# A change to a kernel

A Trainium2 kernel in raw Bass. Each change is traced through the code before it is run; then its result is given, and at the end why.

## The inputs

From the reference program:

~~~python
kernel_name = 'mk_lm_tower_d2_tok_ids768_r4_9f5092'
~~~

The reference program's inputs, by name, type and shape:

~~~text
x: int32 [16, 512]
L0_tok_W_emb: float32 [192, 50257]
L0_tok_W_pos: float32 [512, 192]
L0_attn_in_w: float32 [192, 768]
L0_attn_conv_w: float32 [384, 1, 4]
L0_attn_conv_b: float32 [384]
L0_attn_xproj_w: float32 [384, 129]
L0_attn_A_log: float32 [384, 64]
L0_attn_dt_bias: float32 [384]
L0_attn_D: float32 [384]
L0_attn_out_w: float32 [384, 192]
L0_ffn_router_w: float32 [192, 8]
L0_ffn_router_b: float32 [8]
L0_ffn_w1: float32 [8, 192, 512]
L0_ffn_w2: float32 [8, 192, 512]
L0_ffn_w3: float32 [8, 512, 192]
L1_attn_W_qkv: float32 [192, 576]
L1_attn_b_qkv: float32 [576]
L1_attn_W_out: float32 [192, 192]
L1_attn_b_out: float32 [192]
L1_ffn_gate_weight: float32 [8, 192]
L1_ffn_gate_bias: float32 [8]
L1_ffn_w1: float32 [8, 128, 192]
L1_ffn_w2: float32 [8, 192, 128]
L1_ffn_w3: float32 [8, 128, 192]
L1_ffn_sw1: float32 [128, 192]
L1_ffn_sw2: float32 [192, 128]
L1_ffn_sw3: float32 [128, 192]
~~~

## The kernel

This version passes the check below. Parts that the changes do not touch are left out, as marked.

~~~python
from contextlib import ExitStack
import numpy as np
import concourse.bass as bass
from concourse import mybir
F32 = mybir.dt.float32
BF16 = mybir.dt.bfloat16
I32 = mybir.dt.int32
U32 = mybir.dt.uint32
ALU = mybir.AluOpType
ACT = mybir.ActivationFunctionType
AX = mybir.AxisListType
P = 128
NB = 16
T = 512
# ... lines 15 to 20 stand in the diff
TAPS = 4
E = 8
# ... lines 23 to 27 left out
INTER = 128
# ... lines 29 to 36 left out
class Turn:
    def __init__(self, base, past):
        self.base, self.past = base, past
# ... lines 40 to 43 left out
class Signal:
    def __init__(self, sem, per):
        self.sem, self.per = sem, per
    def at(self, b, n):
        if isinstance(b, Turn):
            return b.base * self.per + (b.past * self.per + n)
        return b * self.per + n
PSLOTS = 3
def items_beside_experts(following):
    items = [("heads", c) for c in range(TC)]
    if following:
        items += [("values", half) for half in range(2)]
    items += [("heads_T", k) for k in range(KT)] + [("attended", half) for half in range(2)]
    rows = [("rows_T", k) for k in range(KT)]
    if following:
        group = HPG * TC
        scores = [("score", q) for q in range(HEADS * TC)]
        items += scores[0:11] + rows + scores[11:15] + [("gate", 0)] + scores[15:group + 4] + [("maxima", 0)]
        items += scores[group + 4:2 * group + 4] + [("maxima", 1)] + scores[2 * group + 4:]
    else:
        items += rows + [("gate", 0)]
    return items
def first_items():
    group = HPG * TC
    scores = [("score", q) for q in range(HEADS * TC)]
# ... lines 69 to 77 stand in the diff
def in_register(eng, value):
    return value if isinstance(value, int) else eng.to_reg(value)
PRODUCTS = ((0, 0), (0, 1), (1, 0), (1, 1), (0, 2), (2, 0))
def tower(nc, tok, emb, pos, in_w, conv_w, conv_b, xproj_w, xproj_dt, a_log, dt_bias, d_skip, out_w,
          router_w, router_b, w1, w2, w3, wq, wk, wv, bq, bk, bv, wo, bo,
          gate_w, gate_b, f1, f3, f2, out):
    ctx = ExitStack()
    with ctx:
# ... lines 86 to 89 left out
        def sig(name, per):
            return Signal(ctx.enter_context(nc.semaphore(name)), per)
# ... lines 92 to 98 left out
        sb = alloc(ctx)
        ident = sb("ident", [P, P])
# ... lines 101 to 104 left out
        before = sb("before", [P, E, E])
# ... lines 106 to 115 left out
        xn = sb("xn", [P, TC, D])
        xnT = sb("xnT", [KP, KT, T])
        scope1 = ExitStack()
        sb = alloc(scope1)
# ... lines 120 to 192 left out
        t_num = small[:, 512:512 + NT]
        t_cmp, t_a, t_b = wide(state[0]), wide(decay[0]), wide(decay[1])
# ... lines 195 to 211 stand in the diff
        w1_sb = sb("w1_sb", [KP, KT, E * HID])
        w2_sb = sb("w2_sb", [KP, KT, E * HID])
# ... lines 214 to 220 left out
        xt_hT = [sb(f"xt_hT{i}", [P, HT * P]) for i in range(2)]
        xt_y = [sb(f"xt_y{i}", [P, D]) for i in range(2)]
# ... lines 223 to 229 stand in the diff
        h_acc = [h, sb("h_acc1", [P, TC, D])]
        parts = [sb(f"parts{i}", [KP, 3, KT, T], BF16) for i in range(2)]
# ... lines 232 to 240 left out
        nm_T = sb("nm_T", [3 * HPG, T], BF16)
        identb = sb("identb", [P, P], BF16)
# ... lines 243 to 249 stand in the diff
        masked = sb("masked", [P, TC, E])
        cmp_gt = sb("cmp_gt", [P, TC, E, E])
# ... lines 252 to 259 left out
        psY = ps("psY", [P, M3, T])
        psW = ps("psW", [P, 3, T])
# ... lines 262 to 268 left out
        dve_set = sig("dve_set", 0)
        dve_set3 = sig("dve_set3", 0)
        act_set = sig("act_set", 0)
        class Norm:
            def __init__(self, name, layers, calls):
                self.step = sig(name + "_step", layers * (2 * TC + 2))
                self.rstd = sig(name + "_rstd", layers)
                self.up = sig(name + "_up", layers)
                self.xn = sig(name + "_xn", layers * TC)
                self.tr = sig(name + "_tr", calls * KT)
                self.T = sig(name + "_T", calls * KT)
        n1, n2, n3, n4 = Norm("n1", 1, 1), Norm("n2", 1, 1), Norm("n3", 1, 1), Norm("n4", 1, 1)
        idx_ready = sig("idx_ready", 1)
        gathered = sig("gathered", 16 * TC)
        h_ready = sig("h_ready", 1)
        x_mm = sig("x_mm", M3)
# ... lines 285 to 345 left out
        qkp = sig("qkp", 4)
# ... lines 347 to 373 left out
        fp1 = sig("fp1", E + 1)
        fp = sig("fp", E + 1)
# ... lines 376 to 398 left out
        def early(s, n):
# ... lines 400 to 406 stand in the diff
        def maximum_of(q):
# ... lines 408 to 410 left out
        def pieces_of(e, following):
            turns = ITEM_TURNS[following]
            j = sum(turns[:e])
            pieces = []
            for n in PIECES[turns[e]]:
                pieces.append(list(range(j, j + n)))
                j += n
            return pieces
        def in_turn(eng, stage):
            stage(0, 0, True, True)
            with eng.Fori(1, NB - 2, 2) as b:
                for half in range(2):
                    stage(Turn(b, half), 1 - half, False, True)
# ... lines 424 to 438 left out
        def drives_at(s):
            q, r = divmod(s + 5, 3)
# ... lines 441 to 456 left out
        def _(sp):
            def load(dst, src):
                sp.dma_start(dst, src).then_inc(loaded.sem, 16)
# ... lines 460 to 475 left out
            sp.dma_start(h_dram[LAST].rearrange("(c p) d -> p c d", p=P),
                         blank[:, 0:D].unsqueeze(1).to_broadcast([P, TC, D])).then_inc(filled.sem, 16)
            sp.dma_start(y_tok[LAST].rearrange("(c p) d -> p c d", p=P),
                         blank[:, 0:D].unsqueeze(1).to_broadcast([P, TC, D])).then_inc(filled.sem, 16)
# ... lines 480 to 484 left out
            def load_c(b, par, g):
# ... lines 486 to 488 left out
                sp.dma_start(c_ring[:, CG * (g % 2):CG * (g % 2 + 1), :],
                             c_dram[par, CG * g:CG * (g + 1), :].unsqueeze(0).to_broadcast([P, CG, T])
# ... lines 491 to 512 left out
            for w, dst in ((w1, w1_sb), (w2, w2_sb)):
                for k in range(KT):
                    sp.dma_start(dst[:, k, :].rearrange("p (e m) -> p e m", e=E),
# ... lines 516 to 519 left out
            def load3(dst, src):
                sp.dma_start(dst, src).then_inc(loaded3.sem, 16)
                n_loads3[0] += 1
            for e in range(E):
                row = sp.value_load(tail[0:1, e:e + 1], min_val=e * ROWS, max_val=e * ROWS + NB * T)
# ... lines 525 to 537 stand in the diff
                row = sp.value_load(table_r[0:1, bass.ds(s, 1)], min_val=0, max_val=E * ROWS)
                if not early(s, AHEAD):
# ... lines 540 to 553 left out
            def lay_out(b, par, which):
                sp.wait_ge(qk_step.sem, qk_step.at(b, 7 * which + 7))
                sp.dma_start(parts_dram[which].rearrange("r (k p) t -> p (r k) t", p=KP),
                             parts[which][:].rearrange("p r k t -> p (r k) t")).then_inc(parts_out.sem, 16)
                sp.wait_ge(parts_out.sem, parts_out.at(b, 16 * (which + 1)))
                dst, sent = ((qs[par], q_sent), (ks[par], k_sent))[which]
                for j, pair in enumerate(PRODUCTS):
                    sp.dma_start(dst[HD * j:HD * (j + 1), :, :],
                                 parts_dram[which, pair[which]].rearrange("(h d) t -> d h t", d=HD)).then_inc(sent.sem, 16)
# ... lines 563 to 575 left out
            sp.wait_ge(n3.xn.sem, TC)
# ... lines 577 to 609 left out
        def _(pool):
            pool.memset(ident[:], 0.0).then_inc(pool_set.sem, 1)
# ... lines 612 to 632 left out
            def rstd_of(norm, b, l):
                pool.wait_ge(norm.step.sem, norm.step.at(b, (2 * TC + 2) * (l + 1)))
                pool.tensor_tensor(rstd[:], vare[:], neg_half[:], ALU.pow).then_inc(norm.rstd.sem, 1)
            def rstd_from_moments(norm, b):
                after(pool, norm.step, b, 2 * TC + 1)
                pool.tensor_tensor(vare[:], mv[:, :, 1], eps[:], ALU.add).then_inc(norm.step.sem, 1)
                after(pool, norm.step, b, 2 * TC + 2)
                pool.tensor_tensor(rstd[:], vare[:], neg_half[:], ALU.pow).then_inc(norm.rstd.sem, 1)
            def number_rows(b):
                after(pool, numbered, b, 0)
                after(pool, x_saved, b, 0)
                pool.tensor_tensor(xr[:, :, D:D + 1].bitcast(I32), token_i[:].unsqueeze(2),
                                   no_number[:].unsqueeze(2).to_broadcast([P, TC, 1]), ALU.add).then_inc(numbered.sem, 1)
# ... lines 646 to 730 left out
            def turn(s, i, last):
                if last is None or last >= 2:
                    copy_numbers(s + 2, (i + 2) % AHEAD, (i + 2) // AHEAD)
                done = in_register(pool, xt_yc.at(s, 1))
                left = None if early(s, 1) else in_register(pool, xt_saved.at(s, 0))
                pool.wait_ge(pool_set.sem, POOL_SETS)
                pool.wait_ge(xt_num_c.sem, done)
                if left is not None:
                    pool.wait_ge(xt_saved.sem, left)
                pool.wait_ge(xt_yc.sem, done)
# ... lines 741 to 748 left out
            rstd_of(n3, 0, 0)
            def batch(b, par, first, following):
                if following:
                    rstd_of(n3, b + 1, 0)
                rstd_of(n4, b, 0)
# ... lines 754 to 765 left out
        def _(act):
            act.wait_ge(loaded.sem, ALL_LOADED)
            act.activation(a_neg[:], a_log_sb[:], ACT.Exp).then_inc(act_set.sem, 1)
            act.wait_ge(dve_set.sem, DVE_SETS)
            def copy_half(norm, b, call, k, dst, bank):
                act.wait_ge(norm.tr.sem, norm.tr.at(b, call * KT + k + 1))
                act.activation(dst[:, k, :], bank, ACT.Copy).then_inc(norm.T.sem, 1)
            def copy_transposed(norm, b, call, dst, banks):
                for k in range(KT):
                    copy_half(norm, b, call, k, dst, banks[k])
            def decays(b, par, v):
# ... lines 777 to 783 left out
            def drive(b, par, n, c):
# ... lines 785 to 788 left out
                if c < TC - 1:
                    act.activation(dT[n % DRIVES][:, c, :], uT[par][:, c, :], ACT.Copy,
                                   scale=bT[par][:, c, n:n + 1]).then_inc(driven_a.sem, 1)
                else:
                    act.activation(b_diag[n % DRIVES][:], ident[:], ACT.Copy,
                                   scale=bT[par][:, c, n:n + 1]).then_inc(driven_a.sem, 1)
            def prepare(b, par, s):
                if s in (45, 47):
                    copy_half(n1, b, 0, (s - 45) // 2, xnT, psP[0:KP, :])
# ... lines 798 to 823 left out
                elif s == 69:
                    after(act, c_mm, b, 1)
                    after(act, c_saved, b, 0)
                    act.activation(c_sb[:], psP[0:NS, :], ACT.Copy).then_inc(c_copied.sem, 1)
# ... lines 828 to 830 left out
                elif s == 71:
                    after(act, b_mm, b, 1)
                    after(act, diagonal, b - 1, 0)
                    act.activation(bT[par][:], psP[:, 0:TC * NS].rearrange("p (c n) -> p c n", c=TC),
                                   ACT.Copy).then_inc(bT_ready.sem, 1)
                elif s in (75, 78, 81):
                    m = (s - 75) // 3
                    after(act, dt_mm, b, m + 1)
                    act.activation(dt[par][:, m, :], psP[:], ACT.Copy).then_inc(dt_ready.sem, 1)
                elif s in (86, 88, 90):
# ... lines 841 to 843 left out
                    act.activation(uT[par][:, :, m * P:(m + 1) * P], psP[:].rearrange("p (c d) -> p c d", c=TC),
                                   ACT.Copy).then_inc(uT_ready.sem, 1)
            def finish(b, s):
                if s in (103, 105, 107):
# ... lines 848 to 850 left out
                    act.activation(gyT[:, m, :], psP[:], ACT.Copy).then_inc(gT_ready.sem, 1)
# ... lines 852 to 888 left out
            def tile_copy(s, i):
# ... lines 890 to 892 left out
                act.activation(xt_T[i][:], psY[0:KP, 0, 0:KT * P], ACT.Copy).then_inc(xt_c.sem, 1)
            def tile_tanh(s, i):
# ... lines 895 to 897 left out
                act.activation(xt_th[i][:], psW[:, 0, :] if i == 0 else psW[:, 2, :], ACT.Tanh, scale=0.5).then_inc(xt_tanh.sem, 1)
            def tile_result(s, i):
# ... lines 900 to 902 left out
                act.activation(xt_y[i][:], psY[:, 1 + i, 0:D], ACT.Copy).then_inc(xt_yc.sem, 1)
            def turn(s, i, last):
# ... lines 905 to 912 left out
                act.activation(xt_hT[i][:], psB[:], ACT.Copy).then_inc(xt_hc.sem, 1)
# ... lines 914 to 919 left out
            tile_result(NT - 1, 1)
            act.wait_ge(loaded3.sem, ALL_LOADED3)
            act.wait_ge(dve_set3.sem, DVE_SETS3)
            for k in range(KT):
                copy_half(n3, 0, 0, k, xqT, FRONT_BANKS[k])
            def copy_maxima(b, g, bank):
                act.wait_ge(nm_tr.sem, nm_tr.at(b, g + 1))
                if not (isinstance(b, int) and g == 0):
                    act.wait_ge(nm_out.sem, nm_out.at(b, 16 * g))
                act.activation(nm_T[:], bank[0:3 * HPG, 0:T // 2].bitcast(BF16), ACT.Copy).then_inc(nm_c.sem, 1)
            def take_item(b, par, items, j):
                kind, i = items[j]
                bank = ITEM_BANKS[j % 2]
                if kind == "maxima":
                    copy_maxima(b + 1, i, bank)
                elif kind == "heads_T":
                    act.wait_ge(heads_tr.sem, heads_tr.at(b, i + 1))
# ... lines 937 to 943 stand in the diff
                                   scale=0.5).then_inc(gate_tanh.sem, 1)
            def take_expert(b, par, e):
# ... lines 946 to 949 left out
                w = EXPERT_ORDER[e]
                for c in range(TC):
                    if c % 2 == 0:
                        act.wait_ge(fout.sem, fout.at(b, 2 * e + c // 2 + 1))
                    act.activation(y_e[e % 2][:, c, :], psY[:, 1 + c // 2, (c % 2) * D:(c % 2 + 1) * D], ACT.Copy,
                                   scale=cw[par][:, c, w:w + 1]).then_inc(fev.sem, 1)
            def tanh_expert(b, e):
                act.wait_ge(fp1.sem, fp1.at(b, e + 1))
                if e >= 3:
                    act.wait_ge(fsilu.sem, fsilu.at(b, e - 2))
                act.activation(th[:, e % 3, :], psW[:, e % 2, :], ACT.Tanh, scale=0.5).then_inc(ftanh.sem, 1)
            def batch(b, par, first, following):
                for i in range(HG * TC):
                    for r in range(HPG):
# ... lines 964 to 967 left out
                        act.activation(pT[i % PSLOTS][:, r, :], psW[:, q % 3, :], ACT.Exp).then_inc(pexp.sem, 1)
                    if i == 1:
                        copy_maxima(b, 2, psY[:, 2, :])
                    if i == 4 and following:
                        for k in range(KT):
# ... lines 973 to 986 stand in the diff
                    take_expert(b + -1, 1 - par, E)
            for j in range(len(FIRST_ITEMS)):
                take_item(-1, 1, FIRST_ITEMS, j)
# ... lines 990 to 997 left out
        def _(dve):
# ... lines 999 to 1007 left out
            dve.tensor_scalar(ident_neg[:], ident[:], -1.0, None, ALU.mult).then_inc(dve_set.sem, 1)
            dve.tensor_scalar(conv_wh[:], conv_w_sb[:], 0.5, None, ALU.mult).then_inc(dve_set.sem, 1)
            dve.tensor_scalar(conv_bh[:], conv_b_sb[:], 0.5, None, ALU.mult).then_inc(dve_set.sem, 1)
            for m in range(M3):
                dve.tensor_scalar(diag_d[:, m, :], ident[:], d_skip_sb[:, m:m + 1], None, ALU.mult).then_inc(dve_set.sem, 1)
                dve.tensor_copy(xproj_qr[:, m, :], xproj_q[:, m, :].to_broadcast([P, P])).then_inc(dve_set.sem, 1)
# ... lines 1014 to 1016 left out
            def layer_norm(norm, b, l, dst, src=h):
                moments(norm, b, l, src)
                normalise(norm, b, l, dst, src)
            def moments(norm, b, l, src):
                statistics(norm, b, l, src)
                aggregates(norm, b, l)
            def statistics(norm, b, l, src):
                for c in range(TC):
                    dve.bn_stats(stats[:, c, :], src[:, c, :]).then_inc(norm.step.sem, 1)
            def means(norm, b):
                dve.wait_ge(norm.step.sem, norm.step.at(b, TC))
                dve.tensor_copy(stat_count[:], stats[:, TC - 1, 0:1]).then_inc(norm.step.sem, 1)
                for c in range(TC):
                    dve.bn_aggr(mv[:, c, :], stats[:, c, :]).then_inc(norm.step.sem, 1)
            def normalise_from_psum(norm, b, dst, src):
# ... lines 1032 to 1034 left out
                for c in range(TC):
                    dve.scalar_tensor_tensor(out=dst[:, c, 0:D], in0=src[:, c, :], scalar=mv[:, c, 0:1],
                                             in1=psP[:, c:c + 1].to_broadcast([P, D]),
                                             op0=ALU.subtract, op1=ALU.mult).then_inc(norm.xn.sem, 1)
            def aggregates(norm, b, l):
                base = (2 * TC + 2) * l
                means(norm, b)
                dve.wait_ge(norm.step.sem, norm.step.at(b, base + 2 * TC + 1))
                dve.tensor_scalar(vare[:], mv[:, :, 1], EPS, None, ALU.add).then_inc(norm.step.sem, 1)
            def normalise(norm, b, l, dst, src):
                dve.wait_ge(norm.rstd.sem, norm.rstd.at(b, l + 1))
                for c in range(TC):
                    dve.tensor_scalar(dst[:, c, 0:D], src[:, c, :], mv[:, c, 0:1], rstd[:, c:c + 1],
                                      ALU.subtract, ALU.mult).then_inc(norm.xn.sem, 1)
# ... lines 1049 to 1135 left out
            def number(b):
                dve.wait_ge(ranked.sem, ranked.at(b, 1))
                dve.tensor_tensor(ahead[:], psP[:, P:P + TC * E].rearrange("p (c e) -> p c e", c=TC),
                                  count[:].unsqueeze(1).to_broadcast([P, TC, E]), ALU.add).then_inc(route.sem, 1)
# ... lines 1140 to 1161 left out
            step = [0]
            def tab_step(ins):
                step[0] += 1
                ins.then_inc(tab.sem, 1)
                dve.wait_ge(tab.sem, step[0])
# ... lines 1167 to 1224 left out
            dve.tensor_copy(identb[:], ident[:]).then_inc(dve_set3.sem, 1)
# ... lines 1226 to 1240 left out
            def split(b, which):
# ... lines 1242 to 1244 left out
                for k in range(KT):
                    dve.wait_ge(qkp.sem, qkp.at(b, 2 * which + k + 1))
# ... lines 1247 to 1250 left out
                dve.tensor_copy(parts[which][:, 0, :, :], qk_f[:]).then_inc(qk_step.sem, 1)
                dve.wait_ge(qk_step.sem, qk_step.at(b, base + 3))
                dve.tensor_tensor(qk_r[:], qk_f[:], parts[which][:, 0, :, :], ALU.subtract).then_inc(qk_step.sem, 1)
                dve.wait_ge(qk_step.sem, qk_step.at(b, base + 4))
                dve.tensor_copy(parts[which][:, 1, :, :], qk_r[:]).then_inc(qk_step.sem, 1)
                dve.wait_ge(qk_step.sem, qk_step.at(b, base + 5))
                dve.tensor_tensor(qk_f[:], qk_r[:], parts[which][:, 1, :, :], ALU.subtract).then_inc(qk_step.sem, 1)
                dve.wait_ge(qk_step.sem, qk_step.at(b, base + 6))
                dve.tensor_copy(parts[which][:, 2, :, :], qk_f[:]).then_inc(qk_step.sem, 1)
# ... lines 1260 to 1267 left out
            def take_values(b, half, bank):
                dve.wait_ge(vp.sem, vp.at(b, half + 1))
                for c in (2 * half, 2 * half + 1):
                    src = bank[:, (c % 2) * D:(c % 2 + 1) * D]
                    dve.tensor_tensor(vA[:, c, :, 0:HD], src.rearrange("p (h d) -> p h d", d=HD),
                                      bv_sb[:].rearrange("p (h d) -> p h d", d=HD), ALU.add).then_inc(v_ready.sem, 1)
            def take_attended(b, par, half, bank):
                h = h_acc[par]
                two = slice(2 * half, 2 * half + 2)
                dve.wait_ge(ao.sem, ao.at(b, half + 1))
                dve.tensor_tensor(h[:, two, :], h[:, two, :], bank[:, 0:2 * D].rearrange("p (c d) -> p c d", c=2),
                                  ALU.add).then_inc(resid3.sem, 1)
                dve.wait_ge(resid3.sem, resid3.at(b, half + 1))
                for c in (2 * half, 2 * half + 1):
                    dve.bn_stats(stats[:, c, :], h[:, c, :]).then_inc(n4.step.sem, 1)
# ... lines 1283 to 1290 left out
            def take_item(b, par, items, j, following):
                kind, i = items[j]
                bank = ITEM_BANKS[j % 2]
                if kind == "heads":
                    take_heads(b, i, bank)
                elif kind == "values":
                    take_values(b + 1, i, bank)
                elif kind == "attended":
                    take_attended(b, par, i, bank)
                elif kind == "score":
                    maximum(b + 1, i, bank)
                if (kind, i) == NORMALISE_AFTER[following] and not (isinstance(b, int) and b < 0):
                    normalise(n4, b, 0, xn, h_acc[par])
# ... lines 1304 to 1315 left out
            def enter(b, par):
                add_experts(b, h_in[par])
                moments(n3, b, 0, h_in[par])
                normalise(n3, b, 0, xn, h_in[par])
            def silu_expert(b, e):
# ... lines 1321 to 1323 left out
                dve.scalar_tensor_tensor(out=sl[:], in0=th[:, e % 3, :], scalar=1.0, in1=psW[:, e % 2, :],
                                         op0=ALU.add, op1=ALU.mult).then_inc(fsilu.sem, 1)
            def gate_expert(b, e):
                dve.wait_ge(fsilu.sem, fsilu.at(b, e + 1))
                dve.wait_ge(fp.sem, fp.at(b, e + 1))
                if e >= 2:
                    dve.wait_ge(fout.sem, fout.at(b, 2 * (e - 1)))
                h2 = psW[:, 2, :] if e % 2 == 0 else psY[:, 0, :]
                dve.scalar_tensor_tensor(out=hid[e % 2][:], in0=sl[:], scalar=0.5, in1=h2,
                                         op0=ALU.mult, op1=ALU.mult).then_inc(fhid.sem, 1)
            def batch(b, par, first, following):
# ... lines 1335 to 1337 left out
                if following:
# ... lines 1339 to 1342 left out
                dve.tensor_tensor(h_acc[par][:], h_in[par][:], bo_sb[:].unsqueeze(1).to_broadcast([P, TC, D]), ALU.add).then_inc(based.sem, 1)
                copy_group(0)
                if following:
                    split(b + 1, 0)
                copy_group(1)
                if following:
                    split(b + 1, 1)
# ... lines 1350 to 1365 stand in the diff
                def gate_step(ins):
# ... lines 1367 to 1369 left out
                def ranks(v, n):
                    vi = v.unsqueeze(3).to_broadcast([P, TC, n, n])
                    vj = v.unsqueeze(2).to_broadcast([P, TC, n, n])
# ... lines 1373 to 1376 left out
                    gate_step(dve.tensor_tensor(eq, eq, before[:, 0:n, 0:n].unsqueeze(1).to_broadcast([P, TC, n, n]), ALU.mult))
# ... lines 1378 to 1382 left out
                gate_step(dve.tensor_tensor(gate_v[:], gate_s[:], gate_b_sb[:].unsqueeze(1).to_broadcast([P, TC, E]), ALU.add))
# ... lines 1384 to 1386 left out
                gate_step(dve.tensor_tensor(pair(masked), pair(gate_v),
                                            group_v[:].unsqueeze(3).to_broadcast([P, TC, 4, 2]), ALU.add))
# ... lines 1389 to 1397 left out
            for which in range(2):
                split(0, which)
            for half in range(2):
                take_values(0, half, ITEM_BANKS[half])
            for j in range(len(FIRST_ITEMS)):
                take_item(-1, 1, FIRST_ITEMS, j, True)
# ... lines 1404 to 1409 left out
        def _(pe):
# ... lines 1411 to 1413 left out
            def transpose_half(norm, src, k, bank):
                for c in range(TC):
                    mm = pe.transpose(bank[:, c * P:(c + 1) * P], src[:, c, k * KP:(k + 1) * KP], ident[:])
                mm.then_inc(norm.tr.sem, 1)
            def transposes(norm, src, banks=(psW[0:KP, 0, :], psW[0:KP, 1, :])):
                for k in range(KT):
                    transpose_half(norm, src, k, banks[k])
            def logits(w, done, bank):
# ... lines 1422 to 1425 left out
                mm.then_inc(done, 1)
# ... lines 1427 to 1452 left out
            def prepare(b, par, s):
# ... lines 1454 to 1501 left out
                elif 72 <= s < 72 + 3 * M3 and (s - 72) % 3 < 2:
                    m, part = divmod(s - 72, 3)
# ... lines 1504 to 1510 left out
                    else:
                        pe.matmul(psP[:], ident[:], work_a[:, m, :], start=False, stop=False)
                        pe.matmul(psP[:], ident[:], relu_x[:, m, :], start=False, stop=True).then_inc(dt_mm.sem, 1)
# ... lines 1514 to 1601 left out
            def tile_transpose(s, i, more):
# ... lines 1603 to 1605 left out
                for k in range(KT):
                    mm = pe.transpose(psY[0:KP, 0, k * P:(k + 1) * P], xt_in[i][:, k * KP:(k + 1) * KP], ident[:])
                mm.then_inc(xt_tr.sem, 1)
            def tile_products(s, i):
# ... lines 1610 to 1613 left out
                h1, h2 = (psW[:, 0, :], psW[:, 1, :]) if i == 0 else (psW[:, 2, :], psC[:])
                for w, dst in ((w1_sb, h1), (w2_sb, h2)):
                    for k in range(KT):
                        mm = pe.matmul(dst, xt_T[i][:, k * P:(k + 1) * P], w[:, k, bass.ds(e * HID, HID)],
                                       start=(k == 0), stop=(k == KT - 1))
                mm.then_inc(xt_hp.sem, 1)
            def tile_out(s, i):
# ... lines 1621 to 1624 left out
                for t in range(HT):
                    mm = pe.matmul(psY[:, 1 + i, 0:D], xt_hT[i][:, t * P:(t + 1) * P], w3_sb[:, t, bass.ds(e * D, D)],
                                   start=(t == 0), stop=(t == HT - 1))
                mm.then_inc(xt_out.sem, 1)
            def turn(s, i, last):
# ... lines 1630 to 1636 left out
                for t in range(HT):
                    mm = pe.transpose(psB[:, t * P:(t + 1) * P], xt_hid[i % 2][:, t * P:(t + 1) * P], ident[:])
# ... lines 1639 to 1644 left out
            tile_turns(pe, turn, group)
            tile_out(NT - 1, 1)
# ... lines 1647 to 1669 stand in the diff
                pe.wait_ge(pool_set.sem, POOL_SETS)
                pe.wait_ge(mx.sem, split_up)
# ... lines 1672 to 1675 left out
            def wait_taken(b, kind, i):
# ... lines 1677 to 1684 left out
                elif kind == "score":
                    pe.wait_ge(mx.sem, mx.at(b + 1, maximum_of(i)))
                elif kind == "maxima":
                    pe.wait_ge(nm_c.sem, nm_c.at(b + 1, i + 1))
                elif kind == "rows_T":
                    pe.wait_ge(n4.T.sem, n4.T.at(b, i + 1))
                elif kind == "gate":
                    pe.wait_ge(gate_tanh.sem, gate_tanh.at(b, 1))
            def transpose_rows(src, k, bank):
                for c in range(TC):
                    mm = pe.transpose(bank[0:KP, c * P:(c + 1) * P], src[:, c, k * KP:(k + 1) * KP], ident[:])
                return mm
            def item(b, par, items, j):
# ... lines 1698 to 1701 left out
                if kind == "heads":
                    if i == 0:
                        pe.wait_ge(og_c.sem, og_c.at(b, HG))
                    for g in range(HG):
                        mm = pe.transpose(bank[:, g * P:(g + 1) * P], og[:, g, i * P:(i + 1) * P], ident[:])
# ... lines 1707 to 1709 left out
                elif kind == "heads_T":
                    if i == 0:
                        pe.wait_ge(a_norm.sem, a_norm.at(b, 2 * TC))
                    transpose_rows(xn, i, bank).then_inc(heads_tr.sem, 1)
                elif kind == "attended":
                    if i == 0:
                        pe.wait_ge(heads_T.sem, heads_T.at(b, KT))
                    for c in (2 * i, 2 * i + 1):
                        for k in range(KT):
                            mm = pe.matmul(bank[:, (c % 2) * D:(c % 2 + 1) * D], xnT[:, k, c * P:(c + 1) * P],
                                           wo_sb[:, k, :], start=(k == 0), stop=(k == KT - 1))
                    mm.then_inc(ao.sem, 1)
                elif kind == "score":
                    if i == 0:
                        laid_out(b + 1)
                    hd, c = divmod(i, TC)
                    pe.matmul(bank[:], qs[1 - par][0:96, hd, c * P:(c + 1) * P], ks[1 - par][0:96, hd, :],
                              start=True, stop=True).then_inc(s1.sem, 1)
                elif kind == "maxima":
                    transpose_maxima(b + 1, i, bank)
# ... lines 1730 to 1759 stand in the diff
                if e >= 1:
                    pe.wait_ge(fev.sem, fev.at(b, TC * (e - 1) + 2 * half + 2))
                for c in (2 * half, 2 * half + 1):
                    mm = pe.matmul(psY[:, 1 + half, (c % 2) * D:(c % 2 + 1) * D],
# ... lines 1764 to 1777 stand in the diff
                    if q >= 3:
                        pe.wait_ge(pexp.sem, pexp.at(b, q - 2))
                    pe.matmul(psW[:, q % 3, :], ks[par][0:99, HPG * g + r, kc * P:(kc + 1) * P], qs[par][0:99, HPG * g + r, :],
                              start=True, stop=True).then_inc(s2.sem, 1)
                def weighted_values(i):
                    g, kc = divmod(i, TC)
# ... lines 1784 to 1792 left out
                for i in range(HG * TC):
# ... lines 1794 to 1799 left out
                    if i == 1:
                        transpose_maxima(b, 2, psY[:, 2, :])
                    if i == 4 and following:
# ... lines 1803 to 1810 stand in the diff
                        pe.wait_ge(qk_step.sem, qk_step.at(b + 1, 9))
                    for step, piece in enumerate(pieces_of(e, following)):
                        if not first:
                            expert_step(b + -1, 1 - par, e, step)
                        for j in piece:
                            item(b, par, ITEMS[following], j)
                if not first:
                    for half in range(2):
# ... lines 1819 to 1825 stand in the diff
def kernel(x, L0_tok_W_emb, L0_tok_W_pos, L0_attn_in_w, L0_attn_conv_w, L0_attn_conv_b, L0_attn_xproj_w,
# ... lines 1827 to 1835 left out
    arrays = {
# ... lines 1837 to 1844 left out
        "wq": W[:, 0:D], "wk": W[:, D:2 * D], "wv": W[:, 2 * D:],
        "bq": by_tile(bias[0:D], KP), "bk": by_tile(bias[D:2 * D], KP), "bv": bias[2 * D:],
        "wo": L1_attn_W_out, "bo": L1_attn_b_out,
        "gate_w": np.asarray(L1_ffn_gate_weight).T, "gate_b": L1_ffn_gate_bias,
        "f1": ffn(L1_ffn_w1, L1_ffn_sw1), "f3": ffn(L1_ffn_w3, L1_ffn_sw3), "f2": ffn(L1_ffn_w2, L1_ffn_sw2),
# ... lines 1850 to 1858 left out
~~~

## The check

Each version is built for the chip and then run in the instruction-level simulator with its race detector on. The run must end, and the outputs must be finite and agree with the reference within bounds. A version can fail by a data race, a semaphore race, a deadlock, NaN or inf, wrong values, a read of memory that it has not written, or a refusal by the build. The simulator fills memory that was never written with NaN and refuses most reads of bytes that still belong to an earlier tile.

## Change 1, to the kernel above

~~~diff
--- before.py
+++ after.py
@@ -15,6 +15,7 @@
 TC = T // P
 D = 192
 KP, KT = 96, 2
+KM, KR = 128, 64
 DI = 384
 M3 = DI // P
 NS = 64
@@ -69,9 +70,8 @@
     return scores[0:group + 4] + [("maxima", 0)] + scores[group + 4:2 * group + 4] + [("maxima", 1)] + scores[2 * group + 4:]
 ITEMS = {True: items_beside_experts(True), False: items_beside_experts(False)}
 FIRST_ITEMS = first_items()
-ITEM_TURNS = {True: [5, 5, 8, 8, 8, 8, 7, 7, 7], False: [4, 4, 0, 0, 3, 0, 0, 0, 0]}
-PIECES = {0: [0, 0, 0, 0, 0, 0], 3: [1, 1, 1, 0, 0, 0], 4: [1, 1, 1, 1, 0, 0], 5: [1, 1, 1, 1, 1, 0],
-          7: [1, 1, 1, 1, 1, 2], 8: [1, 1, 1, 2, 1, 2]}
+ITEM_TURNS = {True: [7, 7, 7, 7, 7, 7, 7, 7, 7], False: [4, 4, 0, 0, 3, 0, 0, 0, 0]}
+PIECES = {0: [0, 0, 0, 0, 0], 3: [1, 1, 1, 0, 0], 4: [1, 1, 2, 0, 0], 7: [1, 1, 2, 1, 2]}
 NORMALISE_AFTER = {True: ("score", 3), False: ("attended", 1)}
 assert all(sum(ITEM_TURNS[f]) == len(ITEMS[f]) for f in (True, False))
 EXPERT_ORDER = [E] + list(range(E))
@@ -195,17 +195,22 @@
         scope1.close()
         scope3 = ctx.enter_context(ExitStack())
         sb = alloc(scope3)
-        wq_sb = sb("wq_sb", [KP, KT, D])
-        wk_sb = sb("wk_sb", [KP, KT, D])
-        wv_sb = sb("wv_sb", [KP, KT, D])
+        wq_sb = sb("wq_sb", [KM, D])
+        wk_sb = sb("wk_sb", [KM, D])
+        wv_sb = sb("wv_sb", [KM, D])
+        wq_rest = sb("wq_rest", [2 * KR, KP])
+        wk_rest = sb("wk_rest", [2 * KR, KP])
+        wv_rest = sb("wv_rest", [KR, D])
         bqk_sb = sb("bqk_sb", [KP, 2, KT])
         bv_sb = sb("bv_sb", [P, D])
         wo_sb = sb("wo_sb", [KP, KT, D])
         bo_sb = sb("bo_sb", [P, D])
-        gate_w_sb = sb("gate_w_sb", [KP, KT, E])
+        gate_w_sb = sb("gate_w_sb", [KM, E])
+        gate_w_rest = sb("gate_w_rest", [KR, E])
         gate_b_sb = sb("gate_b_sb", [P, E])
-        f1_sb = sb("f1_sb", [KP, KT, E + 1, INTER])
-        f3_sb = sb("f3_sb", [KP, KT, E + 1, INTER])
+        f1_sb = sb("f1_sb", [KM, E + 1, INTER])
+        f3_sb = sb("f3_sb", [KM, E + 1, INTER])
+        f_rest = sb("f_rest", [2 * KR, E + 1, INTER])
         f2_sb = sb("f2_sb", [INTER, E + 1, D])
         scope2 = ExitStack()
         sb = alloc(scope2)
@@ -223,7 +228,7 @@
         scope2.close()
         sb = alloc(scope3)
         h_in = [sb(f"h_in{i}", [P, TC, D]) for i in range(2)]
-        xqT = sb("xqT", [KP, KT, T])
+        xqT = sb("xqT", [P, 2, T])
         y_in = sb("y_in", [P, TC, D])
         prob_cur = sb("prob_cur", [P, TC])
         y_b = sb("y_b", [P, TC, D], BF16)
@@ -243,7 +248,7 @@
         og = sb("og", [P, HG, T])
         r_sum = sb("r_sum", [P, TC, HEADS])
         cw = [sb(f"cw{i}", [P, TC, E + 1]) for i in range(2)]
-        rows_T = [sb(f"rows_T{i}", [KP, KT, T]) for i in range(2)]
+        rows_T = [sb(f"rows_T{i}", [P, 2, T]) for i in range(2)]
         gate_s = sb("gate_s", [P, TC, E])
         gate_v = sb("gate_v", [P, TC, E])
         group_v = sb("group_v", [P, TC, 4])
@@ -400,7 +405,7 @@
             return isinstance(s, int) and s < n
         def loaded_upto(s, i, group, more):
             return 16 * (s // AHEAD + 1) if isinstance(s, int) else xt_loaded[i].at(group[0], 16 + 16 * more)
-        FRONT_BANKS = (psY[0:KP, 0, :], psY[0:KP, 1, :])
+        FRONT_BANKS = (psY[:, 0, :], psY[:, 1, :])
         Q_BANKS = (psY[0:KP, 2, :], psY[0:KP, 0, :])
         K_BANKS = (psY[0:KP, 1, :], psY[0:KP, 2, :])
         ITEM_BANKS = (psB, psC)
@@ -525,13 +530,19 @@
                 sp.dma_start(x_sorted[bass.ds(row, P), :], blank[:]).then_inc(filled.sem, 16)
             for vec, dst in ((bv, bv_sb), (bo, bo_sb), (gate_b, gate_b_sb)):
                 load3(dst[:], vec.rearrange("(o n) -> o n", o=1).to_broadcast([P, vec.shape[0]]))
-            for w, dst in ((wq, wq_sb), (wk, wk_sb), (wv, wv_sb), (wo, wo_sb), (gate_w, gate_w_sb)):
-                load3(dst[:], w.rearrange("(k p) m -> p k m", p=KP))
+            for w, dst in ((wq, wq_sb), (wk, wk_sb), (wv, wv_sb), (gate_w, gate_w_sb)):
+                load3(dst[:], w[0:KM, :])
+            for w, dst in ((wq, wq_rest), (wk, wk_rest)):
+                for m in range(2):
+                    load3(dst[m * KR:(m + 1) * KR, :], w[KM:D, m * KP:(m + 1) * KP])
+            for w, dst in ((wv, wv_rest), (gate_w, gate_w_rest)):
+                load3(dst[:], w[KM:D, :])
+            load3(wo_sb[:], wo.rearrange("(k p) m -> p k m", p=KP))
             load3(bqk_sb[:, 0, :], bq)
             load3(bqk_sb[:, 1, :], bk)
-            for w, dst in ((f1, f1_sb), (f3, f3_sb)):
-                for k in range(KT):
-                    load3(dst[:, k], w[:, k * KP:(k + 1) * KP, :].rearrange("e p i -> p e i"))
+            for m, (w, dst) in enumerate(((f1, f1_sb), (f3, f3_sb))):
+                load3(dst[:], w[:, 0:KM, :].rearrange("e p i -> p e i"))
+                load3(f_rest[m * KR:(m + 1) * KR], w[:, KM:D, :].rearrange("e p i -> p e i"))
             load3(f2_sb[:], f2.rearrange("e i d -> i e d"))
             sp.wait_ge(filled.sem, 16 * (FILLS + E))
             def load_tile(s, i):
@@ -937,7 +948,7 @@
                     act.activation(xnT[:, i, :], bank[0:KP, :], ACT.Copy).then_inc(heads_T.sem, 1)
                 elif kind == "rows_T":
                     act.wait_ge(n4.tr.sem, n4.tr.at(b, i + 1))
-                    act.activation(rows_T[par][:, i, :], bank[0:KP, :], ACT.Copy).then_inc(n4.T.sem, 1)
+                    act.activation(rows_T[par][:, i, :], bank[:], ACT.Copy).then_inc(n4.T.sem, 1)
                 elif kind == "gate":
                     act.wait_ge(gate_mm.sem, gate_mm.at(b, 1))
                     act.activation(gate_s[:], bank[:, 0:TC * E].rearrange("p (c e) -> p c e", c=TC), ACT.Tanh,
@@ -973,14 +984,17 @@
                             copy_half(n3, b + 1, 0, k, xqT, FRONT_BANKS[k])
                 for e in range(E + 1):
                     pieces = pieces_of(e, following)
+                    for piece in pieces[0:2]:
+                        for j in piece:
+                            take_item(b, par, ITEMS[following], j)
                     if not first:
                         tanh_expert(b + -1, e)
-                    for piece in pieces[0:4]:
+                    for piece in pieces[2:3]:
                         for j in piece:
                             take_item(b, par, ITEMS[following], j)
                     if e >= 1 and not first:
                         take_expert(b + -1, 1 - par, e - 1)
-                    for piece in pieces[4:]:
+                    for piece in pieces[3:]:
                         for j in piece:
                             take_item(b, par, ITEMS[following], j)
                 if not first:
@@ -1350,16 +1364,16 @@
                 copy_group(2)
                 for e in range(E + 1):
                     pieces = pieces_of(e, following)
-                    for piece in pieces[0:4]:
+                    for piece in pieces[0:3]:
                         for j in piece:
                             take_item(b, par, ITEMS[following], j, following)
                     if not first:
                         silu_expert(b + -1, e)
-                    for j in pieces[4]:
+                    for j in pieces[3]:
                         take_item(b, par, ITEMS[following], j, following)
                     if not first:
                         gate_expert(b + -1, e)
-                    for j in pieces[5]:
+                    for j in pieces[4]:
                         take_item(b, par, ITEMS[following], j, following)
             def choose_experts(b, cw):
                 count = [0]
@@ -1647,23 +1661,35 @@
             pe.wait_ge(dve_set3.sem, DVE_SETS3)
             pe.wait_ge(loaded3.sem, ALL_LOADED3)
             pe.wait_ge(xt_yc.sem, NT)
+            def transpose_split(src, part, bank):
+                for c in range(TC):
+                    if part == 0:
+                        rows = src[:, c, 0:KM]
+                    else:
+                        rows = src[:, c, KM:D].unsqueeze(1).to_broadcast([P, 2, KR])
+                    mm = pe.transpose(bank[:, c * P:(c + 1) * P], rows, ident[:])
+                return mm
             def front_transposes(b):
                 pe.wait_ge(n3.xn.sem, n3.xn.at(b, TC))
-                transposes(n3, xn, FRONT_BANKS)
-            def project(b, which, m):
-                if which == 0 and m == 0:
+                for part in range(2):
+                    transpose_split(xn, part, FRONT_BANKS[part]).then_inc(n3.tr.sem, 1)
+            def project(b, which):
+                if which == 0:
                     pe.wait_ge(n3.T.sem, n3.T.at(b, KT))
-                if which == 1 and m == 1:
+                else:
                     pe.wait_ge(qk_step.sem, qk_step.at(b, 1))
-                w = (wq_sb, wk_sb)[which]
-                for k in range(KT):
-                    mm = pe.matmul((Q_BANKS, K_BANKS)[which][m], w[:, k, m * KP:(m + 1) * KP], xqT[:, k, :], start=(k == 0), stop=(k == KT - 1))
-                mm.then_inc(qkp.sem, 1)
+                w, rest = ((wq_sb, wq_rest), (wk_sb, wk_rest))[which]
+                banks = (Q_BANKS, K_BANKS)[which]
+                for m in range(2):
+                    pe.matmul(banks[m], w[:, m * KP:(m + 1) * KP], xqT[:, 0, :], start=True, stop=False)
+                for m in range(2):
+                    rows = slice(m * KR, (m + 1) * KR)
+                    mm = pe.matmul(banks[m], rest[rows, :], xqT[rows, 1, :], start=False, stop=True)
+                    mm.then_inc(qkp.sem, 1)
             def project_values(half, bank):
                 for c in (2 * half, 2 * half + 1):
-                    for k in range(KT):
-                        mm = pe.matmul(bank[:, (c % 2) * D:(c % 2 + 1) * D], xqT[:, k, c * P:(c + 1) * P],
-                                       wv_sb[:, k, :], start=(k == 0), stop=(k == KT - 1))
+                    pe.matmul(bank[:, (c % 2) * D:(c % 2 + 1) * D], xqT[:, 0, c * P:(c + 1) * P], wv_sb[:], start=True, stop=False)
+                    mm = pe.matmul(bank[:, (c % 2) * D:(c % 2 + 1) * D], xqT[0:KR, 1, c * P:(c + 1) * P], wv_rest[:], start=False, stop=True)
                 mm.then_inc(vp.sem, 1)
             def transpose_maxima(b, g, bank):
                 split_up = in_register(pe, mx.at(b, split_of(g)))
@@ -1730,30 +1756,24 @@
                 elif kind == "rows_T":
                     if i == 0:
                         pe.wait_ge(n4.xn.sem, n4.xn.at(b, TC))
-                    transpose_rows(xn, i, bank).then_inc(n4.tr.sem, 1)
+                    transpose_split(xn, i, bank).then_inc(n4.tr.sem, 1)
                 elif kind == "gate":
                     pe.wait_ge(n4.T.sem, n4.T.at(b, KT))
                     for c in range(TC):
-                        for k in range(KT):
-                            mm = pe.matmul(bank[:, c * E:(c + 1) * E], rows_T[par][:, k, c * P:(c + 1) * P], gate_w_sb[:, k, :],
-                                           start=(k == 0), stop=(k == KT - 1))
+                        pe.matmul(bank[:, c * E:(c + 1) * E], rows_T[par][:, 0, c * P:(c + 1) * P], gate_w_sb[:], start=True, stop=False)
+                        mm = pe.matmul(bank[:, c * E:(c + 1) * E], rows_T[par][0:KR, 1, c * P:(c + 1) * P], gate_w_rest[:], start=False, stop=True)
                     mm.then_inc(gate_mm.sem, 1)
             def laid_out(b):
                 pe.wait_ge(q_sent.sem, q_sent.at(b, 16 * 6))
                 pe.wait_ge(k_sent.sem, k_sent.at(b, 16 * 6))
             front_transposes(0)
             for which in range(2):
-                for m in range(KT):
-                    project(0, which, m)
+                project(0, which)
             for half in range(2):
                 project_values(half, ITEM_BANKS[half])
             pe.wait_ge(v_ready.sem, TC)
             for j in range(len(FIRST_ITEMS)):
                 item(-1, 1, FIRST_ITEMS, j)
-            def expert_in(b, par, e, weight, dst, k, done):
-                mm = pe.matmul(dst, weight[:, k, EXPERT_ORDER[e], :], rows_T[par][:, k, :], start=(k == 0), stop=(k == KT - 1))
-                if k == KT - 1:
-                    mm.then_inc(done.sem, 1)
             def expert_out(b, e, half):
                 if half == 0:
                     pe.wait_ge(fhid.sem, fhid.at(b, e + 1))
@@ -1764,14 +1784,18 @@
                                    hid[e % 2][:, c * P:(c + 1) * P], f2_sb[:, EXPERT_ORDER[e], :], start=True, stop=True)
                 mm.then_inc(fout.sem, 1)
             def expert_step(b, par, e, step):
-                if step < 4:
-                    which, k = divmod(step, KT)
+                w = EXPERT_ORDER[e]
+                banks = (psW[:, e % 2, :], psW[:, 2, :] if e % 2 == 0 else psY[:, 0, :])
+                if step < 2:
                     if step == 0 and e >= 2:
                         pe.wait_ge(fhid.sem, fhid.at(b, e - 1))
-                    dst = psW[:, e % 2, :] if which == 0 else psW[:, 2, :] if e % 2 == 0 else psY[:, 0, :]
-                    expert_in(b, par, e, (f1_sb, f3_sb)[which], dst, k, (fp1, fp)[which])
+                    pe.matmul(banks[step], (f1_sb, f3_sb)[step][:, w, :], rows_T[par][:, 0, :], start=True, stop=False)
+                elif step == 2:
+                    for m, done in enumerate((fp1, fp)):
+                        rows = slice(m * KR, (m + 1) * KR)
+                        pe.matmul(banks[m], f_rest[rows, w, :], rows_T[par][rows, 1, :], start=False, stop=True).then_inc(done.sem, 1)
                 elif e >= 1:
-                    expert_out(b, e - 1, step - 4)
+                    expert_out(b, e - 1, step - 3)
             def batch(b, par, first, following):
                 def scores_less_maximum(i, r):
                     (g, kc), q = divmod(i, TC), i * HPG + r
@@ -1803,8 +1827,8 @@
                         front_transposes(b + 1)
                     if i == 5:
                         pe.wait_ge(nm_c.sem, nm_c.at(b, HG))
-                    if 5 <= i < 9 and following:
-                        project(b + 1, (i - 5) // KT, (i - 5) % KT)
+                    if i in (5, 7) and following:
+                        project(b + 1, (i - 5) // 2)
                 weighted_values(HG * TC - 1)
                 for e in range(E + 1):
                     if e == 1 and following:
@@ -1819,7 +1843,7 @@
                         expert_out(b + -1, E, half)
             in_turn(pe, batch)
             for e in range(E + 1):
-                for step in range(6):
+                for step in range(5):
                     expert_step(NB - 1, 1, e, step)
             for half in range(2):
                 expert_out(NB - 1, E, half)
~~~

### Trace

1. Hunks in order.
- Constants: `KM, KR = 128, 64`. `ITEM_TURNS[True]` becomes nine 7s, and `PIECES` lists go from six entries to five.
- Weights: `wq_sb`, `wk_sb`, `wv_sb`, `gate_w_sb`, `f1_sb`, `f3_sb` hold rows 0:128. The `*_rest` tiles hold rows 128:192; the q, k and f ones hold two 64-row halves.
- `xqT` and `rows_T` become `[P, 2, T]`; `FRONT_BANKS` covers 128 partitions.
- SP: loads are re-cut, on semaphore `loaded3`.
- ACT: `rows_T` copies `bank[:]`, and tanh moves after two pieces. DVE: silu follows three pieces.
- PE: `transpose_split`, `project(b, which)`, `project_values`, gate, `expert_step` with five steps, `project` at i = 5 and 7, final loop `range(5)`.

2. Item counts. The following list is 4 heads + 2 values + 2 heads_T + 2 attended + 48 scores + 2 rows + 1 gate + 2 maxima = 63 = 9·7. The other list is 4+2+2+2+1 = 11 = 4+4+3. Each `PIECES` entry sums to its key, and the assert holds. Five pieces meet steps 0..4 on PE. ACT consumes `[0:2]`, `[2:3]`, `[3:]`; DVE consumes `[0:3]`, `[3]`, `[4]`. Every item is taken once, in order.

3. Loads. The `w[0:KM, :]` pieces are [128,192] and, for the gate, [128,8]. `w[KM:D, m*KP:(m+1)*KP]` is [64,96] into `dst[m*KR:(m+1)*KR, :]`. The f1 slice rearranges to [128,9,128], and `f_rest[64:128]` receives f3. All 128 partitions of each full tile and both halves of each rest tile are written. Old `load3` calls: 3+5+2+4+1 = 15; new: 3+4+4+2+1+2+4+1 = 21. Does `ALL_LOADED3` follow? Its definition is left out. `n_loads3[0] += 1` in `load3` counts calls as they are traced, and the SP body stands before the ACT and PE bodies that use the name. Nothing printed fixes it at 15·16, so no failure can be read from the page.

4. Space. Old bytes per partition: 4608 for the three projections, 64 gate, 18432 for f1 and f3. New: 2304+1536, 64, 9216+4608. The set shrinks by 768+4608 bytes; `xqT` and `rows_T` keep 4096 bytes per partition. No space fault.

5. Transposes. Part 0 reads 128 columns of `xn`. Part 1 reads `src[:, c, KM:D].unsqueeze(1).to_broadcast([P, 2, KR])`, 2·64 = 128 columns, with step 0 on a free dim. Output row r and row 64+r both hold column 128+r. The partition dim of the operand is untouched, which is what the Trainium skill's SBUF page asks of an operand; later dims are element steps, and a repeated read is harmless. Each part writes all 128 partitions and 4·128 columns of its bank. `copy_half` then copies `FRONT_BANKS[k]`, 128 partitions, into `dst[:, k, :]`. `n3.tr` still rises by 2 and `n4.tr` by one per rows item. Does a build check refuse a 3-D input here? Nothing printed says so.

6. Arithmetic of `project`. Bank m receives rows 0:128 against `xqT[:, 0, :]`, then rows 128:192 against `xqT[rows, 1, :]`. For m = 1, `rest[64:128]` holds columns 96:192 and `xqT[64:128, 1]` holds the duplicate. Both operands start at partition 64, a legal row-tile position. Sums cover 192 terms. Values and gate use `[0:KR, 1]` with rest tiles at partition 0, which also match.

7. Accumulation bits and row tiles. Could one start flag clear an open group? In `project` the two open groups lie in different banks. In `project_values` and the gate, column group c is complete before c+1 starts, so losing its bits costs nothing. In `expert_step`, steps 0 and 1 open `psW[:, e%2]` and `psW[:, 2]` or `psY[:, 0]`; items between write only `psB`/`psC`. The skill's PSUM page warns that two row tiles of one mode must not write one bank together. Within one call the tiles at rows 0:64 and 64:128 go to `banks[0]` and `banks[1]`, always distinct. Neighbours into the same bank are full-height matmuls, of another mode, and between Q's m = 0 and K's m = 1 halves, which both write `psY[:, 2]`, stands PE's wait `qk_step.at(b, 1)`.

8. Bank reuse in `project`. At i = 5, `nm_c.at(b, HG)` frees `psY[:, 2]` and `n3.T` KT frees `psY[:, 0]` and `psY[:, 1]`. At i = 7, K writes `psY[:, 1]` (front bank, freed) and `psY[:, 2]`, Q's m = 0. The wait `qk_step.at(b, 1)` is the first DVE read of Q. Does that wait hang, now that it also stands before K's m = 0? DVE reaches `split(b+1, 0)` after `copy_group(0)`; HG·TC = 12, so group 0 is i = 0..3, and PE trips 5 and 6 do not depend on the split. `qkp` reaches 2 at i = 5, which the split needs. For b = 0, Q is issued entirely before the wait. No cycle in the printed lines.

9. Expert turn e, seven items i0..i6.
- PE: s0 i0 s1 i1 s2 i2 i3 s3 i4 s4 i5 i6.
- ACT: i0 i1 tanh(e) i2 i3 take(e-1) i4 i5 i6.
- DVE: i0..i3 silu(e) i4 gate(e) i5 i6.

tanh needs `fp1` from s2, which PE reaches after i1, taken by ACT or DVE without any expert wait in this turn. take(e-1) needs s3 and s4; between them stands i4, whose bank was i2's, taken before take or silu. i6 reuses i4's bank: ACT frees it after take, which waits for nothing of PE's past s4, earlier on PE; DVE frees it after silu. s3 waits `fhid.at(b, e)`, gate(e-1), done in the previous turn. gate(e) waits `fout` 2(e-1), outputs through e-2, issued in turn e-1. No cycle.

10. Overwrite guards. s0 at e ≥ 2 waits `fhid` e-1, so gate(e-2) has read its second bank and silu(e-2) its first; tanh precedes silu through `ftanh`. s1 inherits that wait. At e = 1, `psY[:, 0]` is covered by `qk_step.at(b + 1, 9)`, issued before the turn's steps. `th` has three slots with `fsilu` e-2 awaited. `expert_out` waits `fev` of the expert before.

11. Data-bearing items at their new places. heads are j = 0..3, heads_T j = 6, 7; attended 0 at j = 8 (e = 1, i1) needs j = 7, which ACT takes as i0, before tanh. Score 3 is j = 13 (e = 1, i6), so `normalise` precedes rows at j = 21, 22 (e = 3, i0, i1). Gate j = 27 (e = 3, i6) needs both row copies, taken before tanh(3). Maxima 0 at j = 33 (e = 4, i5) needs maxima that DVE makes by j = 28 (i0), before silu(4). Maxima 1 at j = 50 (e = 7, i1) follows j = 49 (i0). `rows_T[par]` is written while the experts read `rows_T[1 - par]`.

12. End loop. `range(5)` for batch NB-1 runs s0..s4 for nine experts, then `expert_out(E)` twice: 18 `fout`, 9 each of `fp1` and `fp`, as `E + 1` requires. The ACT and DVE tails are left out but wait on the same totals.

13. Weighing. No printed line leads to a failure. The riskiest new access is the 64-row matmul at partition 64 reading the duplicated slab; it closes with `to_broadcast([P, 2, KR])` plus the full-height copy `bank[:]`. Residual doubt lies in the unseen `ALL_LOADED3` and in the broadcast transpose input. The forecast is a pass.

Verdict before the run: it passes the check (chance of passing: 82 in 100).

### Result

The version was refused by the build.

~~~text
AssertionError: matmul: the stationary operand (lhsT) lowers to [[768, 128], [0, 2], [1, 64]], which must be a [K, M] pattern with exactly one free dimension (got 3 dims including the partition dim); slice or rearrange lhsT so its free dims merge (the compiler back end: "RHS AP can only have one free dimension")
  line 1423, in tower: @block.tensor
  line 1769, in _: front_transposes(0)
  line 1675, in front_transposes: transpose_split(xn, part, FRONT_BANKS[part]).then_inc(n3.tr.sem, 1)
  line 1670, in transpose_split: mm = pe.transpose(bank[:, c * P:(c + 1) * P], rows, ident[:])
~~~

## Trying a fix

Step 5 asked about a 3-D transpose input but left it open; the build refuses it. The stationary operand is `rows` for part 1: `src[:, c, KM:D].unsqueeze(1).to_broadcast([P, 2, KR])`. The message's [768, 128] is the partition dim, rows of TC·D = 768 elements; [0, 2] is the broadcast and [1, 64] the KR columns. A step of 0 cannot merge with a step of 1, so two free dims remain where one is allowed. `front_transposes(0)` meets it first, and the `rows_T` item calls the same helper. A repair that keeps the row tiles must still put columns 128:192 at partitions 0:64 and 64:128 of `xqT` and `rows_T`, since `project` and `expert_step` read both copies. Two plain [128, 64] transposes inside `transpose_split` do that and mend both callers, leaving tile sizes and weights alone.

~~~diff
--- before.py
+++ after.py
@@ -1665,8 +1665,8 @@
                 for c in range(TC):
                     if part == 0:
-                        rows = src[:, c, 0:KM]
+                        mm = pe.transpose(bank[:, c * P:(c + 1) * P], src[:, c, 0:KM], ident[:])
                     else:
-                        rows = src[:, c, KM:D].unsqueeze(1).to_broadcast([P, 2, KR])
-                    mm = pe.transpose(bank[:, c * P:(c + 1) * P], rows, ident[:])
+                        for m in range(2):
+                            mm = pe.transpose(bank[m * KR:(m + 1) * KR, c * P:(c + 1) * P], src[:, c, KM:D], ident[:])
                 return mm
             def front_transposes(b):
~~~

Each input now has one free dim of 64 or 128 columns, and the two outputs at partitions 0 and 64 are legal column tiles that together fill the bank for the full-height copy. The helper still returns its last transpose, so `n3.tr` and `n4.tr` keep their counts. The 64-row matmuls at partition 64 and the shifted item order have not run yet, and `ALL_LOADED3` is unseen. These are modest risks, so a pass is likely. Chance of passing: 82 in 100.

The patched version was refused by the build.

~~~text
DOES NOT COMPILE: (Matmult: I-23468)Source Kernel "kernel:"File "kernel.py",line 1670 [INTERNAL_ERROR] [NCC_IBIR151] PSUM partition on transpose matrix multiplication outputs must be 0, got partition 64 instead!
[cut]
~~~

### A second try, on top of the first

The first fault is gone: the stationary operand is no longer the complaint. The patch fell short in the output. NCC_IBIR151, for a kernel line in `transpose_split`, wants a transpose to write PSUM from partition 0. With m = 1, `bank[m * KR:(m + 1) * KR, ...]` starts at 64. The trace is cut after it. Both copies of columns 128:192 are still required. Columns `KR:D` are 128 columns, 64 to 191, so one full transpose from partition 0 leaves columns 128:192 at partitions 64:128. A second, of `KM:D` into `bank[0:KR, ...]`, replaces the unwanted columns 64:128 below. The Trainium skill's PSUM page says that PSUM writes land in issue order, and nothing accumulates here. This keeps exact transposes and every count, and mends both callers.

~~~diff
--- before.py
+++ after.py
@@ -1667,6 +1667,6 @@
                         mm = pe.transpose(bank[:, c * P:(c + 1) * P], src[:, c, 0:KM], ident[:])
                     else:
-                        for m in range(2):
-                            mm = pe.transpose(bank[m * KR:(m + 1) * KR, c * P:(c + 1) * P], src[:, c, KM:D], ident[:])
+                        pe.transpose(bank[:, c * P:(c + 1) * P], src[:, c, KR:D], ident[:])
+                        mm = pe.transpose(bank[0:KR, c * P:(c + 1) * P], src[:, c, KM:D], ident[:])
                 return mm
             def front_transposes(b):
~~~

Both outputs start at partition 0 and both inputs have one free dim, so the two build messages seen are answered. The increment stays on the last transpose. The new risk is that the second transpose overwrites half of the first with only queue order between them, which a race check could judge differently from an accumulation chain. The row tiles at partition 64 and the new item order also have yet to run. A pass remains likelier than not. Chance of passing: 80 in 100.

The patched version passed the check.

The pass confirms that both callers build and that the row tiles at partition 64 and the new item order meet the check; the patched version was not run on a chip. The patch cures the fault for the check and keeps every part of the change, at the price of eight transposes instead of four for part 1. The first try's "legal column tiles" was false for a transpose, as the second message shows.

## Why change 1 failed

One build rule decides the case. The data operand of `pe.transpose` is the stationary one, and the first message allows it a single free dimension. Two free dims merge only if the outer step equals the inner step times the inner count; a broadcast step of 0 over a run of 64 columns does not. Before the change, every printed transpose of `xn` passed a plain slice of KP columns.

A second build rule met only the first try, not the change: a transpose's PSUM output starts at partition 0. The kernel's printed transposes all kept to it.

On a chip. The build refuses this version, so no program exists and nothing reaches a chip.

The trace in hindsight. Step 5 went wrong. It counted the 128 columns correctly and asked "Does a build check refuse a 3-D input here?", then left it at "Nothing printed says so". It tested only that the partition dim was untouched, and called the repeated read harmless. It did not ask which matmul operand the data is, nor whether the free dims collapse to one.

The printed transposes gave a warning: each passes a plain two-dimensional slice, such as `src[:, c, k * KP:(k + 1) * KP]`. They also all write from partition 0, which the first try overlooked when it took the column-tile positions of a matmul to hold for a transpose. Step 13 did rank the broadcast input as a residual doubt but still forecast a pass. Its "No printed line leads to a failure" was false, since the printed broadcast line in `transpose_split` is the one refused, and the 64-row matmul that it called the riskiest access passed. The 21 loads of step 3 and the 63 items of step 2 hold.

To carry over. When a change hands `pe.transpose` or a matmul's stationary side a broadcast or rearranged view, write out its [step, count] list and check that the free dims merge into one; a step-0 outer dim over a 64-column run does not. Check also that a transpose's output starts at PSUM partition 0.
